# A change to a kernel

A Trainium2 kernel in raw Bass. Each change is traced through the code before it is run; then its result is given, and at the end why.

## The inputs

From the reference program:

~~~python
kernel_name = 'mk_xattn_ffn_d2_seqx_r4_22eaa5'
~~~

The reference program's inputs, by name, type and shape:

~~~text
x: float32 [4, 1024, 256]
ctx_1024: float32 [4, 77, 256]
mask_1x1xSxS2_fk1: float32 [1, 1, 1024, 77]
mask_Bx1xSxS2_bk1: bool [4, 1, 1024, 77]
L0_xattn_wq_w: float32 [256, 256]
L0_xattn_wq_b: float32 [256]
L0_xattn_wk_w: float32 [256, 256]
L0_xattn_wk_b: float32 [256]
L0_xattn_wv_w: float32 [256, 256]
L0_xattn_wv_b: float32 [256]
L0_xattn_wo_w: float32 [256, 256]
L0_xattn_wo_b: float32 [256]
L0_ffn_router: float32 [256, 8]
L0_ffn_experts_gate: float32 [8, 256, 128]
L0_ffn_experts_up: float32 [8, 256, 128]
L0_ffn_experts_down: float32 [8, 128, 256]
L0_ffn_shared_gate: float32 [256, 256]
L0_ffn_shared_up: float32 [256, 256]
L0_ffn_shared_down: float32 [256, 256]
L1_xattn_Wq: float32 [256, 256]
L1_xattn_bq: float32 [256]
L1_xattn_Wk: float32 [256, 256]
L1_xattn_bk: float32 [256]
L1_xattn_Wv: float32 [256, 256]
L1_xattn_bv: float32 [256]
L1_xattn_Wo: float32 [256, 256]
L1_xattn_bo: float32 [256]
L1_ffn_ln1_g: float32 [256]
L1_ffn_ln1_b: float32 [256]
L1_ffn_w1: float32 [1024, 256]
L1_ffn_b1: float32 [1024]
L1_ffn_ln2_g: float32 [1024]
L1_ffn_ln2_b: float32 [1024]
L1_ffn_w2: float32 [256, 1024]
L1_ffn_b2: float32 [256]
~~~

## The kernel

This version passes the check below. Parts that the changes do not touch are left out, as marked.

~~~python
from contextlib import ExitStack
import numpy as np
import concourse.bass as bass
from concourse import mybir
F32 = mybir.dt.float32
F32R = mybir.dt.float32r
BF16 = mybir.dt.bfloat16
U8 = mybir.dt.uint8
ALU = mybir.AluOpType
ACT = mybir.ActivationFunctionType
AX = mybir.AxisListType
P = 128
B, SQ, D = 4, 1024, 256
SK = 77
HEADS, DH = 16, 16
G = D // P
HG = HEADS // G
T = B * SQ // P
TB = SQ // P
CK = -(-HG * SK // P)
LASTK = HG * SK - (CK - 1) * P
QH = P // 4
NE, TOPK, DE, DS = 8, 2, 128, 256
CH = NE + DS // P
ST = 4
NG = T // ST
GW = ST * P
HID = 1024
KH = HID // P
MLP_ROWS = ("g1", "c1", "b1", "g2", "c2", "b2")
EPS = 1e-5
NEG = -1e9
HUGE = 3e38
MAGIC = 1.5 * 2.0 ** 23
SCORE = DH ** -0.5
def piece(t, width):
    return bass.ds(t * width, width)
def hold(dve, sem, value, spare):
    dve.wait_ge(sem, value)
    dve.memset(spare, 0.0)
def count(eng, sem, n):
    if n > 0:
        eng.wait_ge(sem, n)
def lay_out_steps(step, lead, lag=0):
    for t in range(-lead, T + lag):
        step(t, t % 2, lambda k: 0 <= t + k < T)
def run_steps(eng, step, lead, lag=0):
    first, last = lag, T - lead
    some = lambda t: lambda k: 0 <= t + k < T
    for t in range(-lead, first):
        step(t, t % 2, some(t))
    pairs = (last - first) // 2
    with eng.Fori(0, pairs) as i:
        for u in range(2):
            step(2 * i + (first + u), (first + u) % 2, lambda k: True)
    for t in range(first + 2 * pairs, T + lag):
        step(t, t % 2, some(t))
NORM_STEPS = 8
def norm_variance(dve, sb, r, s_r):
    dve.tensor_scalar(r[:, 0, :], sb["mv"][:, :, 1], EPS, None, ALU.add).then_inc(s_r, 1)
def norm_root(act, r, s_r, s_sd):
    act.wait_ge(s_r, 1)
    act.activation(r[:, 1, :], r[:, 0, :], ACT.Sqrt).then_inc(s_sd, 1)
# ... lines 64 to 76 left out
def load_phase(nc, dram, sb):
    with ExitStack() as ctx:
        s_c = ctx.enter_context(nc.semaphore("const_step"))
# ... lines 80 to 82 left out
        def _(sp):
            sp.dma_start(sb["ctx"][:], rows(dram["ctx"])).then_inc(sb["att_in"][0], 16)
            sp.dma_start(sb["aw"][0][:], rows(dram["aw"][0])).then_inc(sb["att_in"][0], 16)
            for b in range(B):
                sp.dma_start(sb["x"][:, b * TB:(b + 1) * TB, :],
                             dram["x"][b].rearrange("(t p) d -> p t d", p=P)).then_inc(sb["x_in"][b], 16)
            sp.dma_start(sb["gu"][:], rows(dram["gu"])).then_inc(sb["moe_in"], 16)
            sp.dma_start(sb["dn"][:], rows(dram["dn"])).then_inc(sb["moe_in"], 16)
            sp.dma_start(sb["rt"][:], rows(dram["rt"])).then_inc(sb["moe_in"], 16)
            sp.dma_start(sb["aw"][1][:], rows(dram["aw"][1])).then_inc(sb["att_in"][1], 16)
            sp.dma_start(sb["m1"][:], rows(dram["m1"])).then_inc(sb["att_in"][1], 16)
        @block.scalar
        def _(act):
            for n in range(2):
                done = sb["att_in"][n]
                act.dma_start(sb["bqkv"][n][:], dram["bqkv"][n].rearrange("p (a g) -> p a g", g=G)).then_inc(done, 16)
                act.dma_start(sb["bo"][n][:], dram["bo"][n].broadcast_to([P, D])).then_inc(done, 16)
                if n == 0:
                    act.dma_start(sb["m0"][:], rows(dram["m0"])).then_inc(done, 16)
# ... lines 102 to 122 left out
def norm_and_keys_phase(nc, dram, sb, layer):
    with ExitStack() as ctx:
        sem = lambda n: ctx.enter_context(nc.semaphore(n + str(layer) + sb["tag"]))
        sbt = lambda n, s, d=F32: ctx.enter_context(nc.sbuf_tensor(n + sb["tag"], s, d))
# ... lines 127 to 140 left out
        pst = lambda n, s: ctx.enter_context(nc.psum_tensor(n + sb["tag"], s, F32))
        pk = pst("pk", [P, G, 512])
        pv = pst("pv", [P, 2, 3 * 512])
        po = pk[:, G - 1, :]
        aw, bqkv, bo = sb["aw"][layer], sb["bqkv"][layer], sb["bo"][layer]
        arrived = lambda eng: eng.wait_ge(sb["att_in"][layer], 16 * (5 if layer == 0 else 4))
        block = ctx.enter_context(nc.Block())
        per_head = lambda ap: ap.rearrange("p (h k) -> p h k", k=SK)
        every_head = lambda ap: ap.rearrange("p (a k) -> p a k", a=1).broadcast_to([P, HG, SK])
        own_rows = sb["hmask"][:].rearrange("p (h a) -> p h a", a=1).broadcast_to([P, HG, SK])
        of_batch = lambda b, g: every_head(kt[:, g, b * SK:(b + 1) * SK])
        raw = lambda n: sb[("w1", "w2")[n]][:].rearrange("p k n -> p (k n)")
        rounded = lambda n: sb[("q1", "q2")[n]][:].rearrange("p k n -> p (k n)")
        @block.sync
        def _(sp):
            if layer == 1:
                for name in ("w1", "w2"):
                    sp.dma_start(sb[name][:], dram[name].rearrange("(k p) n -> p k n", p=P)).then_inc(sb["w_in"], 16)
                for name in MLP_ROWS:
                    sp.dma_start(sb[name][:], dram[name].broadcast_to(list(sb[name].shape))).then_inc(sb["mlp_in"], 16)
        @block.gpsimd
        def _(pool):
            if layer == 0:
                pairs = sb["kmask"][:].rearrange("p c (h a) -> p c h a", a=1).broadcast_to([P, CK, HG, DH])
                pool.tensor_copy(sb["sel"][:].rearrange("p c (h d) -> p c h d", d=DH), pairs)
            pool.wait_ge(s_kc, G)
            for b in range(B):
                pool.tensor_tensor(per_head(sb["K"][:, b * G + 1, :]), of_batch(b, 1), own_rows, ALU.mult)
        @block.scalar
        def _(act):
            if layer == 1:
                norm_root(act, r, s_r, s_sd)
            arrived(act)
            for b in range(B):
                if b >= 2:
                    act.wait_ge(s_v, b - 1)
                for k in range(G):
                    c = sb["ctx"][:, k, b * SK:(b + 1) * SK].rearrange("p (a n) -> p a n", a=1)
                    act.activation(rep[b % 2][:, k, 0:HG * SK].rearrange("p (a n) -> p a n", n=SK),
                                   c.broadcast_to([P, HG, SK]), ACT.Copy)
                    act.activation(rep[b % 2][:, k, HG * SK:CK * P], sb["ctx"][:, k, 0:CK * P - HG * SK],
                                   ACT.Copy).then_inc(s_rep, 1)
                if layer == 1 and b == 1:
                    act.wait_ge(sb["w_in"], 2 * 16)
                    for n in range(2):
                        act.activation(rounded(n), raw(n), ACT.Abs, accum_out=rows[:, n:n + 1]).then_inc(s_abs, 1)
            if layer == 0:
                norm_root(act, r, s_r, s_sd)
            else:
                for n in range(2):
                    act.wait_ge(s_abs, 2)
                    act.wait_ge(s_clip, n + 1)
                    act.activation(rounded(n), raw(n), ACT.Copy, bias=-MAGIC)
        @block.vector
        def _(dve):
            def keys():
                for g in range(G):
                    dve.wait_ge(s_kt, g + 1)
                    dve.tensor_scalar(kt[:, g, :], pk[:, g, 0:B * SK], bqkv[:, 1, g:g + 1], SCORE,
                                      ALU.add, ALU.mult).then_inc(s_kc, 1)
            def values(b):
                if b == 0:
                    dve.wait_ge(s_kc, 1)
                dve.tensor_tensor(per_head(sb["K"][:, b * G, :]), of_batch(b, 0), own_rows, ALU.mult)
                dve.wait_ge(s_v, b + 1)
                own_pairs = sb["kmask"][:].rearrange("p c (h a) -> p c h a", a=1).broadcast_to([P, CK, HG, DH])
                for g in range(G):
                    V = sb["V"][:, b * G + g, :, :]
                    v = pv[:, b % 2, 0:CK * D].rearrange("p (c w) -> p c w", w=D)[:, :, g * P:(g + 1) * P]
                    last = dve.tensor_tensor(V.rearrange("p c (h d) -> p c h d", d=DH),
                                             v.rearrange("p c (h d) -> p c h d", d=DH), own_pairs, ALU.mult)
                last.then_inc(s_vb, 1)
            def weights():
                dve.wait_ge(s_tot, 1)
                dve.tensor_scalar(sb["wsi"][:], po[:, 0:2], 1.0 / (HID * D), 1e-5, ALU.mult, ALU.max).then_inc(s_q, 1)
                dve.wait_ge(s_q, 1)
                dve.reciprocal(wsc[:], sb["wsi"][:]).then_inc(s_q, 1)
                dve.wait_ge(s_q, 2)
                for n in range(2):
                    dve.tensor_scalar(raw(n), raw(n), wsc[:, n:n + 1], 1.0, ALU.mult, ALU.min).then_inc(s_q, 1)
                for n in range(2):
                    dve.wait_ge(s_q, 3 + n)
                    dve.tensor_scalar(raw(n), raw(n), -1.0, MAGIC, ALU.max, ALU.add).then_inc(s_clip, 1)
            def stats(b):
                dve.wait_ge(sb["x_in"][b], 16)
                for t in range(b * TB, (b + 1) * TB):
                    last = dve.bn_stats(st[:, t, :], sb["x"][:, t, :])
                last.then_inc(s_bn, 1)
            if layer == 1:
                norm_variance(dve, sb, r, s_r)
            arrived(dve)
            for k in range(G):
                last = dve.tensor_scalar(bvb[:, k, :], sb["ones"][:], bqkv[:, 2, k:k + 1], None, ALU.mult)
            last.then_inc(s_bvb, 1)
            dve.wait_ge(s_bo, 1)
            dve.tensor_tensor(bo[:], bo[:], po[:, 0:D], ALU.add).then_inc(s_bo, 1)
            if layer == 0:
                dve.tensor_scalar(sb["mask"][:, 0:TB, :], sb["m0"][:], NEG, None, ALU.mult).then_inc(s_m, 1)
            else:
                dve.tensor_scalar(sb["mask"][:], sb["m1"][:], 0.0, None, ALU.is_equal).then_inc(s_m, 1)
                dve.wait_ge(s_m, 1)
                dve.tensor_scalar(sb["mask"][:], sb["mask"][:], HUGE, NEG, ALU.mult, ALU.add)
            keys()
            if layer == 1:
                norm_factors(dve, sb, r, s_r, s_sd)
            for b in range(B):
                if layer == 1 and b == B - 1:
                    weights()
                values(b)
                if layer == 0:
                    stats(b)
            if layer == 0:
                dve.wait_ge(s_bn, B)
                for t in range(T):
                    last = dve.bn_aggr(sb["mv"][:, t, :], st[:, t, :])
                last.then_inc(s_bn, 1)
                dve.wait_ge(s_bn, B + 1)
                norm_variance(dve, sb, r, s_r)
                norm_factors(dve, sb, r, s_r, s_sd)
        @block.tensor
        def _(pe):
            pe.wait_ge(s_bvb, 1)
            for k in range(G):
                mm = pe.matmul(po[:, 0:D], bvb[:, k, :], aw[:, k, 3 * D:4 * D], start=(k == 0), stop=(k == G - 1))
            mm.then_inc(s_bo, 1)
            for g in range(G):
                if g == G - 1:
                    pe.wait_ge(s_bo, 2)
                for k in range(G):
                    mm = pe.matmul(pk[:, g, 0:B * SK], aw[:, k, D + g * P:D + (g + 1) * P], sb["ctx"][:, k, :],
                                   start=(k == 0), stop=(k == G - 1))
                mm.then_inc(s_kt, 1)
            for b in range(B):
                if layer == 1 and b == B - 1:
                    pe.wait_ge(s_kc, G)
                    pe.wait_ge(s_abs, 2)
                    pe.matmul(po[:, 0:2], sb["ones"][:], rows[:], start=True, stop=True).then_inc(s_tot, 1)
                pe.wait_ge(s_rep, G * (b + 1))
                if b >= 2:
                    pe.wait_ge(s_vb, b - 1)
                for c in range(CK):
                    for k in range(G):
                        mm = pe.matmul(pv[:, b % 2, c * D:(c + 1) * D], rep[b % 2][:, k, c * P:(c + 1) * P],
                                       aw[:, k, 2 * D:3 * D], start=(k == 0), stop=(k == G - 1))
                mm.then_inc(s_v, 1)
def attention_phase(nc, sb, layer):
    tag = sb["tag"]
    with ExitStack() as ctx:
        sem = lambda n: ctx.enter_context(nc.semaphore(n + tag))
        sbt = lambda n, s, d=F32: ctx.enter_context(nc.sbuf_tensor(n + tag, s, d))
        pst = lambda n, s, d=F32: ctx.enter_context(nc.psum_tensor(n + tag, s, d))
        (padded, logged, refined, normed, xt_ps, xt_sb, q_ps, q_sb, scored, masked, maxed, shifted, exped, pt_ps, pt_sb,
         weighed, recips, o_norm, projected, biased, added, stated) = (sem(n) for n in (
             "padded", "logged", "refined", "normed", "xt_ps", "xt_sb", "q_ps", "q_sb", "scored", "masked", "maxed", "shifted",
             "exped", "pt_ps", "pt_sb", "weighed", "recips", "o_norm", "projected", "biased", "added", "stated"))
        NS = HG * SK
        HS = NS // 2
        chunks = [(g, c) for g in range(G) for c in range(CK)]
        J = -(-len(chunks) // 4)
        pair = lambda n, s: [sbt(f"{n}{i}", s) for i in range(2)]
        xn, xt, q, ot, rc = (pair(n, [P, D]) for n in ("xn", "xt", "q", "ot", "rc"))
        rf = sbt("rf", [P, D])
        sm = pair("sm", [P, G, NS])
        mx = pair("mx", [P, G, HG])
        pr = pair("pr", [P, G, CK * P])
        pt = pair("pt", [P, G * CK, P])
        st = pair("st", [P, 6])
        pA = pst("pA", [P, 512])
        pO = pst("pO", [P, 512])
        pS = pst("pS", [P, 4, 512])
        pT = pst("pT", [P, 2, 512])
        block = ctx.enter_context(nc.Block())
        aw, bqkv, bo = sb["aw"][layer], sb["bqkv"][layer], sb["bo"][layer]
        X, K, V, sel, MV = sb["x"], sb["K"], sb["V"], sb["sel"], sb["mv"]
        of_chunks = lambda j: range(4 * j, min(4 * j + 4, len(chunks)))
        meets = lambda c, h: max(c * P, h * 2 * SK) < min((c + 1) * P, (h + 1) * 2 * SK)
        rounds = [[(c, h) for h in range(4) for c in (h + r,) if c < CK and meets(c, h)] for r in range(2)]
        @block.gpsimd
        def _(pool):
            for u in range(2):
                pool.memset(pr[u][:, :, NS:CK * P], 0.0).then_inc(padded, 1)
            def shift(t, u, g):
                pool.wait_ge(maxed, G * t + g + 1)
                heads = sm[u][:, g, :].rearrange("p (h k) -> p h k", k=SK)
                pool.tensor_tensor(heads, heads,
                                   mx[u][:, g, :].rearrange("p (h a) -> p h a", a=1).broadcast_to([P, HG, SK]),
                                   ALU.subtract).then_inc(shifted, 1)
            def bias(t):
                pool.wait_ge(normed, t + 1)
                pool.tensor_tensor(X[:, t, :], X[:, t, :], bo[:], ALU.add).then_inc(biased, 1)
            def step(t, u, has):
                if has(1):
                    shift(t + 1, 1 - u, 0)
                    shift(t + 1, 1 - u, 1)
                    bias(t + 1)
            lay_out_steps(step, 3, 1)
        @block.tensor
        def _(pe):
            def turn_x(t, u):
                pe.wait_ge(normed, t + 1)
                count(pe, xt_sb, t)
                for k in range(G):
                    mm = pe.transpose(pA[:, k * P:(k + 1) * P], xn[u][:, k * P:(k + 1) * P], sb["ident"][:])
                mm.then_inc(xt_ps, 1)
            def queries(t, u):
                pe.wait_ge(xt_sb, t + 1)
                count(pe, q_sb, t)
                for g in range(G):
                    for k in range(G):
                        mm = pe.matmul(pA[:, D + g * P:D + (g + 1) * P], aw[:, k, g * P:(g + 1) * P],
                                       xt[u][:, k * P:(k + 1) * P], start=(k == 0), stop=(k == G - 1),
                                       skip_group_check=True)
                mm.then_inc(q_ps, 1)
            def scores(t, u):
                pe.wait_ge(q_sb, t + 1)
                for g in range(G):
                    count(pe, masked, G * (t - 1) + g + 1)
                    for half in range(2):
                        own = slice(half * (P // 2), (half + 1) * (P // 2))
                        mm = pe.matmul(pS[:, 2 * g + half, 0:HS], q[u][own, g * P:(g + 1) * P],
                                       K[own, (t // TB) * G + g, half * HS:(half + 1) * HS], start=True, stop=True)
                    mm.then_inc(scored, 1)
            def turn_p(t, u, j):
                if j == 0:
                    if t == 0:
                        pe.wait_ge(padded, 2)
                    pe.wait_ge(exped, G * t + 1)
                if j == 1:
                    pe.wait_ge(exped, G * t + 2)
                count(pe, pt_sb, J * t + j - 1)
                for n in of_chunks(j):
                    g, c = chunks[n]
                    mm = pe.transpose(pT[:, (J * t + j) % 2, (n % 4) * P:(n % 4 + 1) * P],
                                      pr[u][:, g, c * P:(c + 1) * P], sb["ident"][:])
                mm.then_inc(pt_ps, 1)
            def weigh(t, u):
                count(pe, added, t)
                for g in range(G):
                    pe.wait_ge(pt_sb, J * t + g + 2)
                    for r in range(2):
                        for what in range(2):
                            for c, h in rounds[r]:
                                own = slice(h * QH, (h + 1) * QH)
                                left = sel[:, c, own] if what else V[:, (t // TB) * G + g, c, own]
                                at = what * D + g * P
                                mm = pe.matmul(pO[own, at:at + P], left, pt[u][:, g * CK + c, :],
                                               start=(g == 0 and r == 0 and what == 0), stop=(r == 1),
                                               skip_group_check=True)
                mm.then_inc(weighed, 1)
            def project(t, u):
                pe.wait_ge(o_norm, t + 1)
                for k in range(G):
                    mm = pe.matmul(pO[:, 0:D], ot[u][:, k * P:(k + 1) * P], aw[:, k, 3 * D:4 * D],
                                   start=(k == 0), stop=(k == G - 1), skip_group_check=True)
                mm.then_inc(projected, 1)
            def step(t, u, has):
                if has(0):
                    turn_p(t, u, 0)
                    turn_p(t, u, 1)
                if has(2):
                    queries(t + 2, u)
                if has(0):
                    turn_p(t, u, 2)
                if has(-1):
                    project(t - 1, 1 - u)
                if has(2):
                    scores(t + 2, u)
                if has(3):
                    turn_x(t + 3, 1 - u)
                if has(0):
                    weigh(t, u)
            lay_out_steps(step, 4, 1)
        @block.scalar
        def _(act):
            def norm(t, u):
                count(act, xt_ps, t - 1)
                act.activation(xn[u][:], X[:, t, :], ACT.Identity, scale=sb["rs"][:, t:t + 1],
                               bias=sb["nm"][:, t:t + 1]).then_inc(normed, 1)
            def xt_out(t, u):
                act.wait_ge(xt_ps, t + 1)
                count(act, q_ps, t - 1)
                act.activation(xt[u][:], pA[:, 0:D], ACT.Copy).then_inc(xt_sb, 1)
            def exp(t, u, g):
                act.wait_ge(shifted, G * t + g + 1)
                if g == 0:
                    count(act, pt_ps, J * (t - 1))
                act.activation(pr[u][:, g, 0:NS], sm[u][:, g, :], ACT.Exp).then_inc(exped, 1)
            def pt_out(t, u, j):
                if j == 0:
                    count(act, weighed, t - 1)
                act.wait_ge(pt_ps, J * t + j + 1)
                lo, n = 4 * j, len(of_chunks(j))
                act.activation(pt[u][:, lo:lo + n, :].rearrange("p n t -> p (n t)"),
                               pT[:, (J * t + j) % 2, 0:n * P], ACT.Copy).then_inc(pt_sb, 1)
            def inverse(t, u):
                act.wait_ge(weighed, t + 1)
                act.activation(rc[u][:], pO[:, D:2 * D], ACT.Ln).then_inc(logged, 1)
                act.wait_ge(logged, t + 1)
                act.activation(rc[u][:], rc[u][:], ACT.Exp, scale=-1.0).then_inc(recips, 1)
            def step(t, u, has):
                if has(-1):
                    inverse(t - 1, 1 - u)
                if has(0):
                    pt_out(t, u, 0)
                    pt_out(t, u, 1)
                    pt_out(t, u, 2)
                if has(1):
                    exp(t + 1, 1 - u, 0)
                    exp(t + 1, 1 - u, 1)
                if has(3):
                    xt_out(t + 3, 1 - u)
                if has(4):
                    norm(t + 4, u)
            lay_out_steps(step, 4, 1)
        @block.vector
        def _(dve):
            def mask(t, u, g):
                dve.wait_ge(scored, G * t + g + 1)
                count(dve, exped, G * (t - 2) + g + 1)
                every = sb["mask"][:, t if layer else t % TB, :].rearrange("p (a b k) -> p a b k", a=1, b=1)
                dve.tensor_tensor(sm[u][:, g, :].rearrange("p (b h k) -> p b h k", b=2, k=SK),
                                  pS[:, 2 * g:2 * g + 2, 0:HS].rearrange("p b (h k) -> p b h k", k=SK),
                                  every.broadcast_to([P, 2, HG // 2, SK]),
                                  ALU.min if layer else ALU.add).then_inc(masked, 1)
            def largest(t, u, g):
                dve.wait_ge(masked, G * t + g + 1)
                dve.tensor_reduce(mx[u][:, g, :], sm[u][:, g, :].rearrange("p (h k) -> p h k", k=SK),
                                  AX.X, ALU.max).then_inc(maxed, 1)
            def q_out(t, u):
                dve.wait_ge(q_ps, t + 1)
                count(dve, scored, G * (t - 1))
                dve.tensor_tensor(q[u][:].rearrange("p (g n) -> p g n", g=G),
                                  pA[:, D:2 * D].rearrange("p (g n) -> p g n", g=G),
                                  bqkv[:, 0, :].rearrange("p (g a) -> p g a", a=1).broadcast_to([P, G, P]),
                                  ALU.add).then_inc(q_sb, 1)
            def refine(t, u):
                dve.wait_ge(recips, t + 1)
                dve.tensor_tensor(rf[:], pO[:, D:2 * D], rc[u][:], ALU.mult).then_inc(refined, 1)
                dve.wait_ge(refined, 2 * t + 1)
                dve.scalar_tensor_tensor(rc[u][:], rf[:], -2.0, rc[u][:], ALU.add, ALU.mult).then_inc(refined, 1)
            def normalise(t, u):
                count(dve, projected, t - 1)
                dve.wait_ge(refined, 2 * t + 2)
                dve.scalar_tensor_tensor(ot[u][:], pO[:, 0:D], -1.0, rc[u][:], ALU.mult, ALU.mult).then_inc(o_norm, 1)
            def add(t):
                dve.wait_ge(projected, t + 1)
                dve.wait_ge(biased, t + 1)
                dve.tensor_tensor(X[:, t, :], pO[:, 0:D], X[:, t, :], ALU.add).then_inc(added, 1)
            def stats(t, u):
                dve.wait_ge(added, t + 1)
                dve.bn_stats(st[u][:], X[:, t, :]).then_inc(stated, 1)
            def gather(t, u):
                dve.wait_ge(stated, t + 1)
                dve.bn_aggr(MV[:, t, :], st[u][:])
            def step(t, u, has):
                if has(1):
                    largest(t + 1, 1 - u, 0)
                    largest(t + 1, 1 - u, 1)
                if has(-1):
                    refine(t - 1, 1 - u)
                    normalise(t - 1, 1 - u)
                if has(2):
                    q_out(t + 2, u)
                if has(-1):
                    add(t - 1)
                if has(2):
                    mask(t + 2, u, 0)
                if has(-1):
                    stats(t - 1, 1 - u)
                if has(2):
                    mask(t + 2, u, 1)
                if has(-1):
                    gather(t - 1, 1 - u)
            lay_out_steps(step, 4, 1)
def moe_phase(nc, sb):
    tag = sb["tag"]
    with ExitStack() as ctx:
        sem = lambda n: ctx.enter_context(nc.semaphore(n + tag))
        sbt = lambda n, s, d=F32: ctx.enter_context(nc.sbuf_tensor(n + tag, s, d))
        pst = lambda n, s, d=F32: ctx.enter_context(nc.psum_tensor(n + tag, s, d))
        r, s_r, s_sd = sbt("r", [P, 3, T]), sem("rstd_step"), sem("sd")
        (rt_hi, gu_hi, dn_hi, gu_ready, dn_ready, normed, xt_ps, xh_ok, xt_ok, l_ps, l_sb, lt_ps, r_step, dist, exped, r_chain,
         gu_ps, silued, h_ok, hh_ok, hl_ok, dn_ps, added, stated) = (sem(n) for n in (
             "rt_hi", "gu_hi", "dn_hi", "gu_ready", "dn_ready", "normed", "xt_ps", "xh_ok", "xt_ok", "l_ps", "l_sb", "lt_ps", "r_step",
             "dist", "exped", "r_chain", "gu_ps", "silued", "h_ok", "hh_ok", "hl_ok", "dn_ps", "added",
             "stated"))
        NGU = CH * 2 * P
        wgh, wgl = sbt("wgh", [P, G, NGU], F32R), sbt("wgl", [P, G, NGU], F32R)
        wdh, wdl = sbt("wdh", [P, CH, D], F32R), sbt("wdl", [P, CH, D], F32R)
        wrh, wrl = sbt("wrh", [P, G, P], F32R), sbt("wrl", [P, G, P], F32R)
        xn = [sbt(f"xn{i}", [P, D]) for i in range(2)]
        xh, xl = sbt("xh", [P, 2 * G * GW], F32R), sbt("xl", [P, 2 * G * GW], F32R)
        lg = sbt("lg", [P, GW])
        lt = sbt("lt", [P, ST, NE])
        top = sbt("top", [P, ST])
        rank = sbt("rank", [P, ST, NE])
        gt, eq = sbt("gt", [P, ST, NE, NE]), sbt("eq", [P, ST, NE, NE])
        ds_ = sbt("ds", [P, ST, NE])
        ex = sbt("ex", [P, ST, NE])
        en = sbt("en", [P, ST, NE])
        sums = sbt("sums", [P, 2, ST])
        coef = sbt("coef", [P, 2 * ST * NE])
        sg = [sbt(f"sg{i}", [P, GW]) for i in range(2)]
        hf = [sbt(f"hf{i}", [P, GW]) for i in range(2)]
        hh = [sbt(f"hh{i}", [P, GW], F32R) for i in range(2)]
        hl = [sbt(f"hl{i}", [P, GW], F32R) for i in range(2)]
        st = sbt("st", [P, ST, 6])
        av = sbt("av", [P, ST, 2])
        spare = sbt("spare", [P, 1])
        pGU = [pst(f"pGU{i}", [P, 2, GW]) for i in range(2)]
        pD = pst("pD", [P, ST, D])
        pX = pst("pX", [P, 512])
        pL = pst("pL", [P, 512])
        block = ctx.enter_context(nc.Block())
        X = sb["x"][:].rearrange("p t d -> p (t d)")
        MV = sb["mv"][:].rearrange("p t a -> p (t a)")
        RS, NM = sb["rs"], sb["nm"]
        f32 = lambda ap: ap.bitcast(F32)
        TURNS, ROUTE = (1, 2, 3, 4), 6
        def part(j):
            return slice(j * (NGU // ST), (j + 1) * (NGU // ST))
        def xpart(buf, s, k, lo=0, n=GW):
            return buf[:, bass.ds((s % 2) * (G * GW) + (k * GW + lo), n)]
        @block.gpsimd
        def _(pool):
            def low(n, u):
                pool.wait_ge(hh_ok, n + 1)
                pool.wait_ge(dn_ps, n + 1)
                pool.tensor_tensor(hl[u][:], hf[u][:], f32(hh[u][:]), ALU.subtract).then_inc(hl_ok, 1)
            pool.sem_inc(hl_ok, 2)
            pool.wait_ge(dn_hi, 1)
            pool.tensor_tensor(wdl[:], sb["dn"][:], f32(wdh[:]), ALU.subtract).then_inc(dn_ready, 1)
            with pool.Fori(0, NG) as s:
                for c in range(CH):
                    low(s * CH + c, c % 2)
        @block.tensor
        def _(pe):
            pe.sem_inc(xt_ps, 2)
            pe.sem_inc(dn_ps, 2)
            def turn(s, j):
                t = ST * s + j
                pe.wait_ge(normed, t + 1)
                pe.wait_ge(xt_ok, t + 1)
                for k in range(G):
                    mm = pe.transpose(pX[:, k * P:(k + 1) * P], xn[j % 2][:, k * P:(k + 1) * P], sb["ident"][:])
                mm.then_inc(xt_ps, 1)
            def three(out, ah, al, bh, bl, first, last):
                pe.matmul(out, ah, bh, start=first, stop=False)
                pe.matmul(out, ah, bl, start=False, stop=False)
                return pe.matmul(out, al, bh, start=False, stop=last)
            def route(s):
                pe.wait_ge(xt_ok, ST * s + ST + 1)
                pe.wait_ge(r_step, s + 1)
                for k in range(G):
                    mm = three(pL[:], wrh[:, k, :], wrl[:, k, :], xpart(xh, s, k), xpart(xl, s, k),
                               k == 0, k == G - 1)
                mm.then_inc(l_ps, 1)
            def route_back(s):
                pe.wait_ge(l_sb, s + 1)
                for j in range(ST):
                    mm = pe.transpose(pL[:, j * P:(j + 1) * P], lg[:, j * P:(j + 1) * P], sb["ident"][:])
                mm.then_inc(lt_ps, 1)
            def gate_up(s, c):
                n = s * CH + c
                pe.wait_ge(xt_ok, ST * s + ST + 1)
                pe.wait_ge(h_ok, n + 1)
                for a in range(2):
                    at = (2 * c + a) * P
                    for k in range(G):
                        mm = three(pGU[c % 2][:, a, :], wgh[:, k, at:at + P], wgl[:, k, at:at + P],
                                   xpart(xh, s, k), xpart(xl, s, k), k == 0, k == G - 1)
                mm.then_inc(gu_ps, 1)
            def down(s, c):
                n = s * CH + c
                pe.wait_ge(hl_ok, n + 3)
                if c != CH - 1:
                    pe.wait_ge(added, s * (CH - 1) + c + 1)
                for j in range(ST):
                    first = c != CH - 1 and j % 2 == 0
                    h, l = hh[c % 2][:, j * P:(j + 1) * P], hl[c % 2][:, j * P:(j + 1) * P]
                    pe.matmul(pD[:, j, :], h, wdh[:, c, :], start=first, stop=False, skip_group_check=True)
                    pe.matmul(pD[:, j, :], h, wdl[:, c, :], start=False, stop=False, skip_group_check=True)
                    mm = pe.matmul(pD[:, j, :], l, wdh[:, c, :], start=False, stop=(c != CH - 2),
                                   skip_group_check=True)
                mm.then_inc(dn_ps, 1)
            for j in range(ST):
                turn(0, j)
            route(0)
            pe.wait_ge(gu_ready, ST)
            gate_up(0, 0)
            route_back(0)
            pe.wait_ge(dn_ready, 1)
            with pe.Fori(0, NG - 1) as s:
                for c in range(CH):
                    if c in TURNS:
                        turn(s + 1, TURNS.index(c))
                    if c == ROUTE:
                        route(s + 1)
                    if c == ROUTE + 1:
                        route_back(s + 1)
                    if c < CH - 1:
                        gate_up(s, c + 1)
                    else:
                        gate_up(s + 1, 0)
                    down(s, c)
            for c in range(CH):
                if c < CH - 1:
                    gate_up(NG - 1, c + 1)
                down(NG - 1, c)
        @block.scalar
        def _(act):
            norm_root(act, r, s_r, s_sd)
            act.wait_ge(sb["moe_in"], 48)
            act.activation(wdh[:], sb["dn"][:], ACT.Copy).then_inc(dn_hi, 1)
            def weights_high(j):
                act.activation(wgh[:, :, part(j)], sb["gu"][:, :, part(j)], ACT.Copy).then_inc(gu_hi, 1)
            def x_high(s, j):
                act.wait_ge(xt_ps, ST * s + j + 3)
                for k in range(G):
                    last = act.activation(xpart(xh, s, k, j * P, P), pX[:, k * P:(k + 1) * P], ACT.Copy)
                last.then_inc(xh_ok, 1)
            def logits_out(s):
                act.wait_ge(l_ps, s + 1)
                act.activation(lg[:], pL[:], ACT.Copy).then_inc(l_sb, 1)
            def soft(s):
                act.wait_ge(dist, s + 1)
                act.activation(ex[:], ds_[:], ACT.Silu)
                act.activation(en[:], ds_[:], ACT.Silu, scale=-1.0).then_inc(exped, 1)
            def silu(n, u):
                act.wait_ge(gu_ps, n + 1)
                act.activation(sg[u][:], pGU[u][:, 0, :], ACT.Silu).then_inc(silued, 1)
            def high(n, u):
                act.wait_ge(h_ok, n + 3)
                act.wait_ge(dn_ps, n + 1)
                act.activation(hh[u][:], hf[u][:], ACT.Copy).then_inc(hh_ok, 1)
            for j in range(ST):
                weights_high(j)
                x_high(0, j)
            logits_out(0)
            silu(0, 0)
            soft(0)
            with act.Fori(0, NG - 1) as s:
                for c in range(CH):
                    high(s * CH + c, c % 2)
                    if c in TURNS:
                        x_high(s + 1, TURNS.index(c))
                    if c == ROUTE:
                        logits_out(s + 1)
                    silu(s * CH + c + 1, (c + 1) % 2)
                    if c == ROUTE + 2:
                        soft(s + 1)
            for c in range(CH):
                high((NG - 1) * CH + c, c % 2)
                if c < CH - 1:
                    silu((NG - 1) * CH + c + 1, (c + 1) % 2)
        @block.vector
        def _(dve):
            dve.sem_inc(xt_ok, 1)
            dve.sem_inc(r_step, 1)
            dve.sem_inc(h_ok, 2)
            dve.sem_inc(added, 1)
            norm_variance(dve, sb, r, s_r)
            norm_factors(dve, sb, r, s_r, s_sd)
            dve.wait_ge(sb["moe_in"], 48)
# ... lines 705 to 709 left out
            def weights_low(j):
                dve.wait_ge(gu_hi, j + 1)
                dve.tensor_tensor(wgl[:, :, part(j)], sb["gu"][:, :, part(j)], f32(wgh[:, :, part(j)]),
                                  ALU.subtract).then_inc(gu_ready, 1)
            def norm(s, j):
                t = ST * s + j
                dve.wait_ge(xt_ps, t + 1)
                dve.tensor_scalar(xn[j % 2][:], X[:, piece(t, D)], RS[:, bass.ds(t, 1)],
                                  NM[:, bass.ds(t, 1)], ALU.mult, ALU.add).then_inc(normed, 1)
            def x_low(s, j):
                dve.wait_ge(xh_ok, ST * s + j + 1)
                for k in range(G):
                    last = dve.tensor_tensor(xpart(xl, s, k, j * P, P), pX[:, k * P:(k + 1) * P],
                                             f32(xpart(xh, s, k, j * P, P)), ALU.subtract)
                last.then_inc(xt_ok, 1)
            R = 12
# ... lines 726 to 738 left out
            def route_b(s):
                dve.wait_ge(r_chain, s * R + 3)
                dve.tensor_tensor(eq[:], eq[:], sb["lower"][:].rearrange("p (a i) j -> p a (i j)", a=1)
                                  .broadcast_to([P, ST, NE * NE]).rearrange("p a (i j) -> p a i j", j=NE),
                                  ALU.mult).then_inc(r_chain, 1)
                dve.wait_ge(r_chain, s * R + 4)
                dve.tensor_tensor(gt[:], gt[:], eq[:], ALU.add).then_inc(r_chain, 1)
# ... lines 746 to 761 left out
            def product(n, u):
                dve.wait_ge(silued, n + 1)
                dve.wait_ge(hl_ok, n + 1)
                dve.tensor_tensor(hf[u][:], pGU[u][:, 1, :], sg[u][:], ALU.mult).then_inc(h_ok, 1)
            def add(s, c):
                dve.wait_ge(dn_ps, s * CH + c + 3)
                dve.wait_ge(r_chain, (s + 1) * R)
                dve.wait_ge(added, s * (CH - 1) + (c if c < NE else NE) + 1)
                for j in range(ST):
                    xs = X[:, bass.ds((s * ST + j) * D, D)]
                    if c < NE:
                        last = dve.scalar_tensor_tensor(
                            xs, pD[:, j, :], coef[:, bass.ds((s % 2) * (ST * NE) + (j * NE + c), 1)], xs,
                            ALU.mult, ALU.add)
                    else:
                        last = dve.tensor_tensor(xs, pD[:, j, :], xs, ALU.add)
                last.then_inc(added, 1)
            def stats(s):
                hold(dve, added, (s + 1) * (CH - 1) + 1, spare[:])
                for j in range(ST):
                    last = dve.bn_stats(st[:, j, :], X[:, bass.ds((s * ST + j) * D, D)])
                last.then_inc(stated, 1)
            def moments(s):
                hold(dve, stated, 2 * s + 1, spare[:])
                for j in range(ST):
                    last = dve.bn_aggr(av[:, j, :], st[:, j, :])
                last.then_inc(stated, 1)
                dve.wait_ge(stated, 2 * s + 2)
                dve.tensor_copy(MV[:, bass.ds(s * (2 * ST), 2 * ST)], av[:].rearrange("p j a -> p (j a)"))
# ... lines 791 to 833 left out
def mlp_phase(nc, dram, sb):
    with ExitStack() as ctx:
        sem = lambda n: ctx.enter_context(nc.semaphore(n + "_m"))
        sbt = lambda n, s, d=F32: ctx.enter_context(nc.sbuf_tensor(n + "_m", s, d))
        pst = lambda n, s, d=F32: ctx.enter_context(nc.psum_tensor(n + "_m", s, d))
# ... lines 839 to 862 left out
        X = sb["x"][:].rearrange("p t d -> p (t d)")
        out = dram["out"].rearrange("b s d -> (b s) d")
        LEAD, LAG = 6, 1
# ... lines 866 to 868 left out
        def _(sp):
            for t in range(T):
                sp.wait_ge(y_ok, t + 1)
                sp.dma_start(out[t * P:(t + 1) * P, :], tile(t)).then_inc(stored, 16)
            sp.wait_ge(stored, 16 * T)
# ... lines 874 to 879 left out
            def x_affine(t, u):
                if t >= 2:
                    pool.wait_ge(qat_ps, t - 1)
                pool.tensor_scalar(ha[u][:], tile(t), sb["rs"][:, t:t + 1], sb["nm"][:, t:t + 1],
                                   ALU.mult, ALU.add).then_inc(x_step, 1)
                pool.wait_ge(x_step, 3 * t + 1)
                pool.tensor_tensor(ha[u][:], ha[u][:], sb["g1"][:], ALU.mult).then_inc(x_step, 1)
                pool.tensor_tensor(tile(t), tile(t), sb["b2"][:], ALU.add).then_inc(biased, 1)
                pool.wait_ge(x_step, 3 * t + 2)
                pool.tensor_tensor(ha[u][:], ha[u][:], sb["c1"][:], ALU.add).then_inc(x_step, 1)
            def diagonal(t, u):
                pool.wait_ge(xs_ok, 3 * t + 3)
                if t >= 2:
                    pool.wait_ge(up_ps, t - 1)
                pool.tensor_scalar(dg[u][:], sb["ident"][:], col(sa[u], 4), 1.0, ALU.mult, ALU.mult).then_inc(diag_ok, 1)
            def root(t, u):
                pool.wait_ge(var_ok, t + 1)
                pool.tensor_tensor(col(se[u], 4), col(se[u], 3), half[:], ALU.pow).then_inc(rooted, 1)
            def step(t, u, has):
                if has(6):
                    x_affine(t + 6, u)
                if has(5):
                    diagonal(t + 5, 1 - u)
                if has(3):
                    root(t + 3, 1 - u)
            lay_out_steps(step, LEAD, LAG)
        @block.tensor
        def _(pe):
            def turn_x(t, u):
                pe.wait_ge(qx_ok, t + 1)
                if t >= 1:
                    pe.wait_ge(qat_sb, t)
                for k in range(G):
                    mm = pe.transpose(pA[:, k * P:(k + 1) * P], ha[u][:, k * P:(k + 1) * P], sb["ident"][:])
                mm.then_inc(qat_ps, 1)
            def offset(t, u):
                pe.wait_ge(diag_ok, t + 1)
                if t >= 2:
                    pe.wait_ge(gelu_ok, t - 1)
                for n in range(2):
                    half_row = slice(n * 512, (n + 1) * 512)
                    pe.matmul(pU[u][:, half_row], dg[u][:], sb["b1"][:, half_row], start=True, stop=False)
            def up(t, u):
                pe.wait_ge(qat_sb, t + 1)
                for n in range(2):
                    half_row = slice(n * 512, (n + 1) * 512)
                    for k in range(G):
                        mm = pe.matmul(pU[u][:, half_row], qat[u][:, k, :], sb["q1"][:, k, half_row],
                                       start=False, stop=(k == G - 1))
                mm.then_inc(up_ps, 1)
            def turn_h(t, u):
                pe.wait_ge(qh_ok, t + 1)
                if t >= 1:
                    pe.wait_ge(qct_sb, t)
                for k in range(KH):
                    mm = pe.transpose(pC[:, k * P:(k + 1) * P], hn[u][:, k * P:(k + 1) * P], sb["ident"][:])
                mm.then_inc(qct_ps, 1)
            def down(t, u):
                pe.wait_ge(qct_sb, t + 1)
                if t >= 1:
                    pe.wait_ge(y_ok, t)
                for k in range(KH):
                    mm = pe.matmul(pY[:, 0:D], qct[u][:, k, :], sb["q2"][:, k, :], start=(k == 0), stop=(k == KH - 1))
                mm.then_inc(down_ps, 1)
            def step(t, u, has):
                if has(4):
                    turn_x(t + 4, u)
                    offset(t + 4, u)
                if has(1):
                    turn_h(t + 1, 1 - u)
                if has(4):
                    up(t + 4, u)
                if has(1):
                    down(t + 1, 1 - u)
# ... lines 954 to 957 left out
            def x_turned(t, u):
                act.wait_ge(qat_ps, t + 1)
                if t >= 2:
                    act.wait_ge(up_ps, t - 1)
                act.activation(qat[u][:].rearrange("p k n -> p (k n)"), pA[:, 0:D], ACT.Copy,
                               bias=-MAGIC).then_inc(qat_sb, 1)
            def h_rounded(t, u):
                act.wait_ge(hs_ok, 2 * t + 1)
                act.activation(hn[u][:], hn[u][:], ACT.Copy, bias=MAGIC, scale=col(sc[u], 2)).then_inc(qh_ok, 1)
            def squares(t, u):
                act.wait_ge(mean_ok, t + 1)
                if t >= 1:
                    act.wait_ge(squared, t)
                act.activation(sq[:], ge[u][:], ACT.Square, bias=col(se[u], 1),
                               accum_out=col(se[u], 2)).then_inc(squared, 1)
            def h_turned(t, u):
                act.wait_ge(qct_ps, t + 1)
                if t >= 2:
                    act.wait_ge(down_ps, t - 1)
                act.activation(qct[u][:].rearrange("p k n -> p (k n)"), pC[:], ACT.Copy, bias=-MAGIC).then_inc(qct_sb, 1)
            def gelu(t, u):
                act.wait_ge(up_ps, t + 1)
                if t >= 2:
                    act.wait_ge(squared, t - 1)
                    act.wait_ge(centred, t - 1)
                act.activation(ge[u][:], pU[u][:], ACT.Gelu, scale=col(sa[u], 3),
                               accum_out=col(se[u], 0)).then_inc(gelu_ok, 1)
            def step(t, u, has):
                if has(4):
                    x_turned(t + 4, u)
                if has(1):
                    h_rounded(t + 1, 1 - u)
                if has(3):
                    squares(t + 3, 1 - u)
                if has(1):
                    h_turned(t + 1, 1 - u)
                if has(4):
                    gelu(t + 4, u)
# ... lines 996 to 1001 left out
            def mean(t, u):
                dve.wait_ge(gelu_ok, t + 1)
                dve.tensor_scalar(col(se[u], 1), col(se[u], 0), -1.0 / HID, None, ALU.mult).then_inc(mean_ok, 1)
            def centre(t, u):
                dve.wait_ge(mean_ok, t + 1)
                if t >= 2:
                    dve.wait_ge(qct_ps, t - 1)
                dve.scalar_tensor_tensor(hn[u][:], ge[u][:], col(se[u], 1), sb["g2"][:],
                                         ALU.add, ALU.mult).then_inc(centred, 1)
            def variance(t, u):
                dve.wait_ge(squared, t + 1)
                dve.tensor_scalar(col(se[u], 3), col(se[u], 2), 1.0 / HID, EPS, ALU.mult, ALU.add).then_inc(var_ok, 1)
            def scale(t, u):
                dve.wait_ge(rooted, t + 1)
                dve.wait_ge(centred, t + 1)
                dve.scalar_tensor_tensor(hn[u][:], hn[u][:], col(se[u], 4), sb["c2"][:],
                                         ALU.mult, ALU.add).then_inc(affine, 1)
            def largest_h(t, u):
                dve.wait_ge(affine, t + 1)
                dve.tensor_reduce(col(sc[u], 0), hn[u][:], AX.X, ALU.max, apply_absolute_value=True).then_inc(hmax_ok, 1)
            def largest_x(t, u):
                dve.wait_ge(x_step, 3 * t + 3)
                dve.tensor_reduce(col(sa[u], 0), ha[u][:], AX.X, ALU.max, apply_absolute_value=True).then_inc(xmax_ok, 1)
            def unit_h(t, u):
                dve.wait_ge(hmax_ok, t + 1)
                dve.tensor_scalar(col(sc[u], 1), col(sc[u], 0), 1e-5, 1.0 / 127.0, ALU.max, ALU.mult).then_inc(hs1_ok, 1)
            def unit_x(t, u):
                dve.wait_ge(xmax_ok, t + 1)
                dve.tensor_scalar(col(sa[u], 1), col(sa[u], 0), 1e-5, 1.0 / 127.0, ALU.max, ALU.mult).then_inc(xs1_ok, 1)
            def factors_h(t, u):
                dve.wait_ge(hs1_ok, t + 1)
                dve.reciprocal(col(sc[u], 2), col(sc[u], 1)).then_inc(hs_ok, 1)
                dve.tensor_scalar(col(sc[u], 3), col(sc[u], 1), sb["wsi"][:, 1:2], None, ALU.mult).then_inc(hs_ok, 1)
            def factors_x(t, u):
                dve.wait_ge(xs1_ok, t + 1)
                dve.reciprocal(col(sa[u], 2), col(sa[u], 1)).then_inc(xs_ok, 1)
                dve.tensor_scalar(col(sa[u], 3), col(sa[u], 1), sb["wsi"][:, 0:1], None, ALU.mult).then_inc(xs_ok, 1)
            def round_x(t, u):
                dve.wait_ge(xs_ok, 3 * t + 1)
                dve.tensor_scalar(ha[u][:], ha[u][:], col(sa[u], 2), MAGIC, ALU.mult, ALU.add).then_inc(qx_ok, 1)
            def inverse_x(t, u):
                dve.wait_ge(xs_ok, 3 * t + 2)
                dve.reciprocal(col(sa[u], 4), col(sa[u], 3)).then_inc(xs_ok, 1)
            def result(t, u):
                dve.wait_ge(down_ps, t + 1)
                dve.wait_ge(biased, t + 1)
                dve.wait_ge(hs_ok, 2 * t + 2)
                dve.scalar_tensor_tensor(tile(t), pY[:, 0:D], col(sc[u], 3), tile(t), ALU.mult, ALU.add).then_inc(y_ok, 1)
            def step(t, u, has):
                if has(3):
                    mean(t + 3, 1 - u)
                if has(2):
                    scale(t + 2, u)
                if has(0):
                    result(t, u)
                if has(5):
                    largest_x(t + 5, 1 - u)
                if has(2):
                    largest_h(t + 2, u)
                if has(5):
                    unit_x(t + 5, 1 - u)
                if has(2):
                    unit_h(t + 2, u)
                if has(5):
                    factors_x(t + 5, 1 - u)
                if has(2):
                    factors_h(t + 2, u)
                if has(5):
                    inverse_x(t + 5, 1 - u)
                    round_x(t + 5, 1 - u)
                if has(3):
                    centre(t + 3, 1 - u)
                    variance(t + 3, 1 - u)
            lay_out_steps(step, LEAD, LAG)
def build(nc, dram):
    with ExitStack() as ctx:
        sb = {}
        def keep(name, shape, dt=F32):
            sb[name] = ctx.enter_context(nc.sbuf_tensor(name, shape, dt))
# ... lines 1081 to 1093 left out
        for name in ("moe_in", "mlp_in", "w_in"):
            sb[name] = ctx.enter_context(nc.semaphore(name))
        sb["x_in"] = [ctx.enter_context(nc.semaphore(f"x_in{b}")) for b in range(B)]
        sb["att_in"] = [ctx.enter_context(nc.semaphore(f"att_in{n}")) for n in range(2)]
        for name in ("aw", "bqkv", "bo"):
            sb[name] = [None, None]
        def attention_weights(stack, layer):
            for name, shape in (("aw", [P, G, 4 * D]), ("bqkv", [P, 3, G]), ("bo", [P, D])):
                sb[name][layer] = stack.enter_context(nc.sbuf_tensor(f"{name}{layer}", shape, F32))
        def attention(layer):
            with ExitStack() as att:
                sb["tag"] = f"_a{layer}"
                sb["K"] = att.enter_context(nc.sbuf_tensor(f"K{layer}", [P, B * G, HG * SK], F32))
                sb["V"] = att.enter_context(nc.sbuf_tensor(f"V{layer}", [P, B * G, CK, P], F32))
                sb["mask"] = att.enter_context(nc.sbuf_tensor(f"mask{layer}", [P, T if layer else TB, SK], F32))
                if layer == 0:
                    load_phase(nc, dram, sb)
                with ExitStack() as raw:
                    if layer == 1:
                        sb["w1"] = raw.enter_context(nc.sbuf_tensor("w1", [P, G, HID], F32))
                        sb["w2"] = raw.enter_context(nc.sbuf_tensor("w2", [P, KH, D], F32))
# ... lines 1115 to 1118 left out
        for name, shape in (("gu", [P, G, CH * 2 * P]), ("dn", [P, CH, D]), ("rt", [P, G, NE])):
            sb[name] = moe.enter_context(nc.sbuf_tensor(name, shape, F32))
        with ExitStack() as first:
            attention_weights(first, 0)
            sb["m0"] = first.enter_context(nc.sbuf_tensor("m0", [P, TB, SK], F32))
# ... lines 1124 to 1133 left out
def kernel(**inputs):
# ... lines 1135 to 1160 left out
    for name, v in keep.items():
        arrays[name + "_in"] = np.ascontiguousarray(v)
        dram[name] = nc.dram_tensor(name + "_in", v.shape, mybir.dt.from_np(v.dtype), kind="ExternalInput").ap()
    dram["out"] = nc.dram_tensor("out_x", (B, SQ, D), F32, kind="ExternalOutput").ap()
# ... lines 1165 to 1169 left out
~~~

## The check

Each version is built for the chip and then run in the instruction-level simulator with its race detector on. The run must end, and the outputs must be finite and agree with the reference within bounds. A version can fail by a data race, a semaphore race, a deadlock, NaN or inf, wrong values, a read of memory that it has not written, or a refusal by the build. The simulator fills memory that was never written with NaN and refuses most reads of bytes that still belong to an earlier tile. The race detector takes semaphore waits and drains, with what follows from them, as order. Queue order serves between TensorE's matmuls and transposes, except in the row-tile case below; on another engine it does not order a compute instruction's write after an earlier compute instruction's read, whatever the distance. It also counts as data races, when nothing orders them, two engines on one PSUM bank and 32-partition quadrant, reads included; two matmuls from different row tiles of one tiling mode into one bank and quadrant; and two Pool instructions in which different Q7 cores both read or both write the same 16 partitions, the cores being counted from each operand's start partition. A wait on an engine's compute instruction covers its earlier compute instructions. Most reads of SBUF or PSUM bytes last written under another tensor's name are refused, padding included.

## Change 1, to the kernel above

~~~diff
--- before.py
+++ after.py
@@ -339,6 +339,7 @@
             def turn_x(t, u):
                 pe.wait_ge(normed, t + 1)
                 count(pe, xt_sb, t)
+                count(pe, q_sb, t)
                 for k in range(G):
                     mm = pe.transpose(pA[:, k * P:(k + 1) * P], xn[u][:, k * P:(k + 1) * P], sb["ident"][:])
                 mm.then_inc(xt_ps, 1)
@@ -403,10 +404,10 @@
                     turn_p(t, u, 2)
                 if has(-1):
                     project(t - 1, 1 - u)
+                if has(3):
+                    turn_x(t + 3, 1 - u)
                 if has(2):
                     scores(t + 2, u)
-                if has(3):
-                    turn_x(t + 3, 1 - u)
                 if has(0):
                     weigh(t, u)
             lay_out_steps(step, 4, 1)
@@ -446,9 +447,10 @@
                     pt_out(t, u, 2)
                 if has(1):
                     exp(t + 1, 1 - u, 0)
-                    exp(t + 1, 1 - u, 1)
                 if has(3):
                     xt_out(t + 3, 1 - u)
+                if has(1):
+                    exp(t + 1, 1 - u, 1)
                 if has(4):
                     norm(t + 4, u)
             lay_out_steps(step, 4, 1)
@@ -495,12 +497,13 @@
             def step(t, u, has):
                 if has(1):
                     largest(t + 1, 1 - u, 0)
-                    largest(t + 1, 1 - u, 1)
                 if has(-1):
                     refine(t - 1, 1 - u)
                     normalise(t - 1, 1 - u)
                 if has(2):
                     q_out(t + 2, u)
+                if has(1):
+                    largest(t + 1, 1 - u, 1)
                 if has(-1):
                     add(t - 1)
                 if has(2):
~~~

### Trace

1. Hunks in order.
 - `turn_x` gains `count(pe, q_sb, t)`. It touches semaphore `q_sb`, ahead of writes to `pA` columns 0:256.
 - Tensor `step`: `turn_x(t+3)` moves ahead of `scores(t+2)`. It touches `pA`, `xn`, `xt_ps` against `pS`, `q`, `scored`.
 - Scalar `step`: `xt_out(t+3)` now runs between `exp(t+1,.,0)` and `exp(t+1,.,1)`. It touches `pA`, `xt`, `xt_sb` and `sm`, `pr`, `exped`.
 - Vector `step`: `largest(t+1,.,1)` moves behind `refine`, `normalise` and `q_out`. It touches `sm`, `mx`, `maxed`.

2. Bank `pA`. `pst("pA", [P, 512])` in F32 is 2 KiB, one bank. Turns write columns 0:256, queries write 256:512, `xt_out` (ACT) reads the low half and `q_out` (DVE) the high half. The Trainium skill (PSUM) says two engines on one bank and quadrant collide even at disjoint columns. Before the change, `scores(t+2)` waited `q_sb >= t+3` ahead of `turn_x(t+3)`. Does the moved turn now meet `q_out(t+2)`? The new line, called with t+3, waits `q_sb >= t+3`, and `q_out(t+2)` makes that increment. At t=5, `turn_x(8)` waits `q_sb >= 8`, which is `q_out(7)`. The collision is closed.

3. The other `pA` pairs at t=5.
 - `turn_x(8)` against `xt_out(7)`: `count(pe, xt_sb, 8)` covers it.
 - `xt_out(8)` waits `xt_ps >= 9`, so it follows `turn_x(8)`, which follows `q_out(7)`; the two readers are therefore ordered.
 - `queries(8)` waits `xt_sb >= 9`, so it follows `xt_out(8)`; its `count(pe, q_sb, 8)` covers `q_out(7)`.
 - `queries(7)` and `turn_x(8)` are both full-row PE work in queue order, and the query groups are complete before the transposes. No accumulation group is cut in half.

4. Other buffers around the PE move. Does `turn_x` need anything that `scores` used to wait for? It reads `xn[u]`, guarded by `normed`, and `ident`. The `masked` waits in `scores` guard only `pS` and stay with it. `norm(t+4)` waits `xt_ps >= t+3`, the turn of t+2 that last read the same `xn` slot. `scores` keeps its own `q_sb >= t+3`. `weigh` now follows `scores` directly, but it writes `pO`, a different bank, under `added` and `pt_sb`.

5. Scalar move. `exp(6,.,0)` carries `count(act, pt_ps, 15)`, covering turns of p for tile 4, the earlier reader of that `pr` slot. `exp(6,.,1)` still comes later on the same queue, so it inherits that wait, and it waits `shifted >= 14` itself. Did someone use `xt_sb` as proof of the second `exp`? The `xt_sb` waiters are `turn_x` and `queries`, which touch no `pr` or `sm`; `turn_p(.,1)` waits `exped >= 2t+2` explicitly. `xt_out(8)` keeps `q_ps >= 7`, so `queries(6)` has read its `xt` slot.

6. Vector move. `largest(6,.,1)` waits `masked >= 14` itself, so its `sm` read follows the DVE write. Its write to `mx` follows the old `shift(4,.,1)` read: `mask(6,.,1)` waited `exped >= 10`, and that `exp` waited on `shifted`. `shift(6,.,1)` waits `maxed >= 14`. In the next reuse, `mask(8,.,1)` waits `exped >= 14`, which lies behind shift and largest. Nothing passes early.

7. Could the new order lock? In step t, PE passes `queries(t+2)` on step t-1 results (`xt_sb t+3`, `q_sb t+2`). `project(t-1)` needs `normalise`, which needs ACT's `inverse(t-1)`, fed by the previous step's `weigh`. `turn_x(t+3)` needs `q_out(t+2)`, which needs `q_ps t+3` (already issued) and `scored 2t+2` (previous step). DVE reaches `q_out` after `normalise`, before any wait on this step's turn or scores. `xt_out(t+3)` then follows the turn. ACT's `pt_out` calls all precede `xt_out`, so `turn_p(t,.,2)` gets its `pt_sb`. The delayed `exp(t+1,.,1)` is wanted only by step t+1. Pool's later `shift(t+1,.,1)` needs `largest(t+1,.,1)`, whose own wait is only `masked`, and which now stands behind `refine`, `normalise` and `q_out` on the DVE queue. `add(t-1)` needs `biased t`, done in Pool step t-2. No cycle is found.

8. Ends, T=32. At t=-3, `turn_x(0)` counts zero on both. At t=-2, `queries(0)` yields `q_ps 1`, DVE step -2 runs `q_out(0)`, then `turn_x(1)` waits `q_sb >= 1`. At t=28, `turn_x(31)` waits `q_sb >= 31`, given by `q_out(30)` in the same DVE step. At t=29 no turn remains and `scores(31)` finds `q_sb 32`. Each of these semaphores has one incrementing engine, so no wait can be met by a rival increment.

9. Weighing: no fault is found. The riskiest access is `turn_x(t+3)` writing `pA` near the DVE read in `q_out(t+2)`; the added `count(pe, q_sb, t)` closes it, without a cycle. No operand, shape or arithmetic changes. The forecast is a pass.

Verdict before the run: it passes the check (chance of passing: 95 in 100).

### Result

The version passed the check. It also gave the right result on a Trainium2 chip.

## Why change 1 passed

A near version failed with a data race:

~~~text
PsumBankConflict: PSUM bank conflict (core 0): DVE READ(pA_a0) and the earlier PE WRITE(pA_a0) both use PSUM bank 0, partitions 0-31, and nothing orders them: the earlier instruction is PE instruction #54 and engine DVE is only synchronized with PE instructions through #52.
Prior Instruction I-532 :  PE Matmult out=[dt.float32@pA_a0_set+128:[[512, 128], [1, 128]]] in=[dt.float32@ident_set:[[128, 128], [1, 128]], dt.float32@xn1_a0_set+128:[[256, 128], [1, 128]]] start_tensor_calc=True stop_tensor_calc=True is_transpose=True tile_size=(128, 128) tile_position=(0, 0)  update:S[xt_ps_a0]++1
[cut]
~~~

From that version to this one:

~~~diff
--- before.py
+++ after.py
@@ -340,4 +340,5 @@
                 pe.wait_ge(normed, t + 1)
                 count(pe, xt_sb, t)
+                count(pe, q_sb, t)
                 for k in range(G):
                     mm = pe.transpose(pA[:, k * P:(k + 1) * P], xn[u][:, k * P:(k + 1) * P], sb["ident"][:])
~~~

The weak point is bank `pA`. `q_out(t+2)` reads columns 256:512 on DVE, while `turn_x(t+3)` writes columns 0:256 on PE. `pA` is `[P, 512]` in F32, one 2 KiB bank. The PSUM page says two engines on one bank and quadrant collide even at disjoint columns.

In the passing kernel `scores(t+2)` stood ahead of `turn_x(t+3)`, and its `pe.wait_ge(q_sb, t + 1)`, there `q_sb >= t+3`, put the DVE read first. The change moves the turn ahead of that wait. The added `count(pe, q_sb, t)`, called with t+3, waits for the same value.

The near version lacks only that line. Its message names a DVE read of `pA_a0` against PE instruction #54, a transpose from `xn1_a0` into column 128 on, with DVE synchronized only through #52. That fits `turn_x(1)` issued straight after `queries(0)`: `q_out(0)` waits on `q_ps`, which covers the queries and not the two transposes behind them. The message does not name the tile or the reading function, so `turn_x(1)` against `q_out(0)` is likely.

The wait closes no cycle: before `q_out(t+2)` DVE needs only earlier-step results, `projected`, `recips` from `inverse(t-1)`, and `q_ps` from queries issued ahead of the turn.

The trace in hindsight. The forecast was right. Step 2 decided it: the moved turn loses the wait in `scores`, and the new `q_sb` wait restores it with the same value. Steps 7 and 8 added that the wait can always be met; the completed run settles the doubt about a lock. Recounted: `q_sb >= 8` for `turn_x(8)`, `pt_ps` 15 with J=3, `masked` and `shifted` 14, `exped` 10, and the end at T=32 with `q_sb` 31 then 32. One small slip is in step 7: `scored` 2t+2 comes from `scores(t)`, which PE issues in step t-2 and not in the previous step; it is met earlier, so the conclusion stands. None leaned on a left-out line.

To carry over. When a PE write moves ahead of an instruction whose semaphore wait also kept another engine's read of the same PSUM bank and quadrant earlier, check that an equal wait goes with it, even if the columns are disjoint, and that the wait can be met at the new place.
